# A change to a kernel

A Trainium2 kernel in Tile. Each change is traced through the code before it is run; then its result is given, and at the end why.

## The inputs

From the reference program:

~~~python
kernel_name = 'mk_gnn_resnorm_d4_gnn_r8_b444d9'
~~~

The reference program's inputs, by name, type and shape:

~~~text
x: float32 [12500, 128]
src: int32 [200000]
dst: int32 [200000]
edge_attr_32: float32 [200000, 32]
edge_attr_32_n2: float32 [200000, 32]
edge_attr_50: float32 [200000, 50]
edge_type_16: int32 [200000]
edge_weight: float32 [200000]
L0_gnn_fw1: float32 [50, 128]
L0_gnn_fb1: float32 [128]
L0_gnn_fw2: float32 [128, 128]
L0_gnn_fb2: float32 [128]
L0_gnn_aw1: float32 [128, 128]
L0_gnn_ab1: float32 [128]
L0_gnn_aw2: float32 [128, 128]
L0_gnn_ab2: float32 [128]
L0_gnn_ow1: float32 [128, 128]
L0_gnn_ob1: float32 [128]
L0_gnn_ow2: float32 [128, 128]
L0_gnn_ob2: float32 [128]
L2_gnn_W1: float32 [128, 128]
L2_gnn_b1: float32 [128]
L2_gnn_W2: float32 [128, 128]
L2_gnn_b2: float32 [128]
L3_gnn_weight: float32 [8, 128, 128]
L3_gnn_comp: float32 [16, 8]
L3_gnn_attn_w1: float32 [320, 128]
L3_gnn_attn_b1: float32 [128]
L3_gnn_attn_w2: float32 [128, 1]
L3_gnn_attn_b2: float32 [1]
L3_gnn_update: float32 [128, 128]
~~~

## The kernel

This version passes the check below. Parts that the changes do not touch are left out, as marked.

~~~python
from contextlib import ExitStack
import concourse.bass as bass
import concourse.tile as tile
from concourse import mybir
from concourse.masks import make_identity
from concourse._compat import with_exitstack
F32 = mybir.dt.float32
BF16 = mybir.dt.bfloat16
I32 = mybir.dt.int32
AF = mybir.ActivationFunctionType
OP = mybir.AluOpType
AX = mybir.AxisListType
PSUM = bass.MemoryType.PSUM
DRAM = bass.MemoryType.DRAM
P = 128
N = 12500
D = 128
E = 200000
NB = 98
NP = NB * P
NW = NP + P
GE = 512
J = GE // P
NG = -(-E // GE)
EP = NG * GE
T = NG * J
# ... lines 27 to 29 left out
K = 3
ZF = 18
# ... lines 32 to 37 stand in the diff
class Consts:
    def __init__(self, nc, pool):
        self.ident = pool.tile([P, P], F32, name="ident")
        make_identity(nc, self.ident)
        self.row = pool.tile([P, P], F32, name="row")
        nc.gpsimd.iota(self.row, pattern=[[1, P]], base=0, channel_multiplier=0,
                       allow_small_or_imprecise_dtypes=True)
        self.nodes = pool.tile([P, NB + 1], F32, name="nodes")
        nc.gpsimd.iota(self.nodes, pattern=[[P, NB + 1]], base=0, channel_multiplier=1,
                       allow_small_or_imprecise_dtypes=True)
        self.ones = pool.tile([P, P], F32, name="ones")
        nc.vector.memset(self.ones, 1.0)
        self.one_b = pool.tile([P, 1], BF16, name="one_b")
        nc.vector.memset(self.one_b, 1.0)
        self.eps = pool.tile([P, 1], F32, name="eps")
        nc.vector.memset(self.eps, EPS)
        self.before = pool.tile([P, P], BF16, name="before")
        nc.vector.tensor_scalar(self.before, self.row, self.nodes[:, 0:1], None, op0=OP.is_lt)
def bcast(ap, n, parts=P):
    return bass.AP(tensor=ap.tensor, offset=ap.offset, ap=[[0, parts], [1, n]])
def column(ap, n):
    return bass.AP(tensor=ap.tensor, offset=ap.offset, ap=[[1, n], [1, 1]])
# ... lines 60 to 65 left out
def load_const(nc, pool, ap, shape, name, queue=None):
# ... lines 67 to 71 left out
def last_group_of(b):
    g = 0
    while most_node(g + 1) < P * b - 0.5:
        g += 1
# ... lines 76 to 90 stand in the diff
            return wk.tile([P, 1], F32, name=tag, tag=tag)
        def by_group(tag):
            return ps.tile([P, NG], F32, name=tag, tag=tag)
        src = wk.tile([P, T], I32, name="src_in")
        dst = wk.tile([P, T], I32, name="dst_in")
        over = wk.tile([P, T], F32, name="over")
# ... lines 97 to 103 stand in the diff
        yield
        base = wk.tile([1, NG], F32, name="base_f")
        nc.vector.tensor_copy(base, self.base)
        pb = by_group("pb")
        nc.tensor.matmul(pb, c.ones[0:1, :], base, start=True, stop=True)
        step = wk.tile([1, NG], F32, name="step")
        nc.vector.memset(step, float(P))
# ... lines 111 to 116 stand in the diff
                                pb[:, :, None].to_broadcast([P, NG, J]), op=OP.subtract)
        yield
        most, least, good = one("most"), one("least"), one("good")
        nc.vector.tensor_reduce(most, self.drel, axis=AX.X, op=OP.max)
        yield
        whole, rest = E // P, E % P
# ... lines 123 to 126 left out
        nc.vector.scalar_tensor_tensor(good, least, 0.0, good, op0=OP.is_ge, op1=OP.mult)
        nc.vector.tensor_tensor(over.rearrange("p (g j) -> p g j", j=J),
                                self.drel.rearrange("p (g j) -> p g j", j=J),
                                px[:, :, None].to_broadcast([P, NG, J]), op=OP.subtract)
        yield
# ... lines 132 to 148 stand in the diff
        nc.vector.tensor_reduce(few, late, axis=AX.X, op=OP.min)
        gs = least_group_of(HALF)
        nc.vector.scalar_tensor_tensor(few, base[:, gs:gs + 1], P * HALF - 0.5, few, op0=OP.is_ge, op1=OP.mult)
        nc.vector.tensor_tensor(self.fits, few, fits_f, op=OP.mult)
def cols(g):
    return slice(g * J, (g + 1) * J)
def gather(nc, pool, table, idx, name="xg"):
# ... lines 156 to 161 left out
def one_hot(nc, c, pool, at, dtype, width=P, name="oh"):
    oh = pool.tile([P, J, width], dtype, name=name)
# ... lines 164 to 166 left out
def one_hots(nc, c, oh, at):
    for j in range(J):
        nc.vector.tensor_scalar(oh[:, j, :], c.row, at[:, j:j + 1], None, op0=OP.is_equal)
    return oh
def one_hot_weighted(nc, c, oh, at, weight):
    for j in range(J):
        nc.vector.tensor_scalar(oh[:, j, :], c.row, at[:, j:j + 1], weight[:, j:j + 1],
                                op0=OP.is_equal, op1=OP.mult)
    return oh
class Sums:
    def __init__(self, nc, pool, tag):
        self.nc, self.pool, self.tag, self.bank, self.n = nc, pool, tag, None, 0
    def of(self, x, oh):
        if self.n % 4 == 0:
            self.bank = self.pool.tile([P, 4, P], F32, name="pa", tag=self.tag)
        pa = self.bank[:, self.n % 4, :]
        self.n += 1
        for j in range(J):
# ... lines 185 to 203 stand in the diff
    nc.vector.tensor_tensor(eq, row.rearrange("p (j e) -> p j e", j=J),
                            col[:, :, None].to_broadcast([P, J, P]), op=OP.is_equal)
# ... lines 206 to 208 left out
    nc.vector.tensor_reduce(n, ahead, axis=AX.X, op=OP.add)
    off = pool.tile([P, J], F32, name="off")
    nc.vector.scalar_tensor_tensor(off, n, 0.0, past, op0=OP.is_gt, op1=OP.mult)
    to = pool.tile([P, J], I32, name="to")
    nc.vector.tensor_tensor(to, off, at, op=OP.add)
# ... lines 214 to 220 left out
def fill_zero(zero, acc, queue, part=None):
# ... lines 222 to 226 left out
    zero = pool.tile([P, NW // ZF], F32, name="zero")
# ... lines 228 to 230 left out
    def __init__(self, tc, c, x, pool, name):
        self.nc, self.c, self.x, self.pool, self.name = tc.nc, c, x, pool, name
# ... lines 233 to 254 left out
def kernel_body(ctx: ExitStack, tc: tile.TileContext, i, out):
    nc = tc.nc
    consts = ctx.enter_context(tc.tile_pool(name="consts", bufs=1))
    dram = ctx.enter_context(tc.tile_pool(name="dram", bufs=1, space=DRAM))
    c = Consts(nc, consts)
    ed = Edges(tc, c, i, consts)
    tables = [dram.tile([NW if n == 1 else NP, D], F32, name=f"table{n}") for n in range(3)]
    rel_table = dram.tile([NP * NREL, D], F32, name="rel_table")
    wrel_d = dram.tile([NREL, D * D], F32, name="wrel_d")
    upper, lower = (dram.tile([NW, D], F32, name=f"table1_{n}") for n in ("upper", "lower"))
# ... lines 265 to 270 stand in the diff
        setattr(w, n, load_const(nc, consts, i[f"L0_gnn_{n}"], shape, n, nc.scalar))
    w.ab1 = load_const(nc, consts, column(i["L0_gnn_ab1"], D), [P, 1], "ab1", nc.scalar)
    w.ab2 = load_const(nc, consts, bcast(i["L0_gnn_ab2"], D), [P, D], "ab2", nc.scalar)
    for n, shape in (("fw1", [NDF, D]), ("fw2", [D, D]), ("ow1", [D, D]), ("ow2", [D, D])):
# ... lines 275 to 283 left out
        def __init__(self, wk):
            self.comp = load_const(nc, wk, i["L3_gnn_compT"], [NBASIS, NREL], "comp", nc.scalar)
            self.flat = i["L3_gnn_weight"].rearrange("b d o -> b (d o)")
# ... lines 287 to 296 left out
    xp = ctx.enter_context(tc.tile_pool(name="xp", bufs=1))
    x = xp.tile([P, NB, D], F32, name="x")
    acc = xp.tile([P, NW], F32, name="acc")
# ... lines 300 to 303 left out
    def turn(ps, wk, b0, n, name):
        pt = ps.tile([P, 4, P], F32, name="pt")
        for b in range(n):
            nc.tensor.transpose(pt[:, b, :], x[:, b0 + b, :], c.ident)
        xt = wk.tile([P, 4, P], F32, name=name)
        nc.scalar.copy(xt[:, :n], pt[:, :n])
        return xt
# ... lines 311 to 315 left out
        po = ps.tile([P, 4, D], F32, name="po")
# ... lines 317 to 328 left out
        def load(k):
            if k < len(parts):
                b0, n = parts[k]
                xts[k] = wk.tile([P, 4, P], F32, name="xt", tag="xt", bufs=5)
                nc.sync.dma_start(xts[k][:, :n], i["xT"].rearrange("d (b n) -> d b n", n=P)[:, b0:b0 + n, :])
# ... lines 334 to 348 left out
                po = pos[k] = ps.tile([P, 4, D], F32, name="po", tag="po")
# ... lines 350 to 360 left out
        for _ in edges:
# ... lines 362 to 368 left out
    with tc.manual_schedule(), tc.tile_pool(name="n0", bufs=3) as wk, tc.tile_pool(name="prep", bufs=1) as fp, \
            tc.tile_pool(name="prep_ps", bufs=1, space=PSUM) as eps, tc.tile_pool(name="n0p", bufs=2, space=PSUM) as ps:
# ... lines 371 to 382 stand in the diff
        def __init__(self, starts):
            self.todo = {}
            self.starts = starts
        def stage(self, after, f):
            for b, s in self.starts.items():
                self.todo.setdefault(s + after, []).append((f, b))
        def run(self, s):
            for f, b in self.todo.pop(s, ()):
                f(b)
        @property
        def end(self):
            return max(self.todo, default=-1)
# ... lines 395 to 409 left out
    def row_block(table, b):
        return table[b * P:(b + 1) * P, :]
# ... lines 412 to 447 stand in the diff
        def b_add(b):
# ... lines 449 to 456 left out
        def b_store(b):
            if b >= HALF:
                nc.sync.dma_start(row_block(upper, b), x[:, b, :])
            if b < low_blocks:
                nc.sync.dma_start(row_block(lower, b), x[:, b, :])
        for after, f in ((11, b_store), (8, b_norm), (7, b_root), (6, b_add), (4, b_out), (3, b_silu),
# ... lines 463 to 474 stand in the diff
            n = min(SC, T - q * SC)
            t = small.tile([P, SC], I32, name="src_i", tag="src_i", bufs=2)
# ... lines 477 to 480 left out
        L1 = NG + 1
# ... lines 482 to 491 stand in the diff
                if s % 7 != 3 and s > 20 and fill:
                    a, k = fill.pop(0)
# ... lines 494 to 501 left out
            if (g := group(5)) is not None:
                pw = pws[g] = ps.tile([P, J, D], F32, name="pw", tag="pw", bufs=3)
                nc.tensor.matmul(pw, w.ones3, w.fb2, start=True, stop=False)
                h = hs.pop(g)
# ... lines 506 to 519 stand in the diff
                rows[g] = big("dt", dtype=I32)
                nc.sync.dma_start(rows[g].rearrange("p j e -> p (j e)"), i["src_r"][g:g + 1, :].to_broadcast([P, GE]))
                wins[g] = small.tile([P, D], F32, name="win", tag="win", bufs=8)
                table = upper if g >= low_groups else lower
                nc.sync.dma_start(wins[g], table[bass.ds(win_bases[g], P), :])
# ... lines 525 to 543 stand in the diff
                for j in range(J):
                    nc.tensor.matmul(pm[:, j, :], cnt[:, j, :], win, start=True, stop=True)
            if (g := group(4, L1)) is not None:
                oh = pairs.pop(g)[:, 0]
# ... lines 548 to 550 left out
                msg = gp.tile([P, J, D], F32, name="xg", tag="xg")
# ... lines 552 to 560 left out
            if t - 2 in relation_at:
                k = relation_at[t - 2]
# ... lines 563 to 578 stand in the diff
            nc.vector.tensor_tensor(ahead[:, j, :], eq[:, j, :], before, op=OP.mult)
        n = small.tile([P, J], F32, name="n_ahead", tag="n_ahead")
        nc.vector.tensor_reduce(n, ahead, axis=AX.X, op=OP.add)
        past = small.tile([P, J], F32, name="past", tag="past")
        nc.vector.tensor_scalar(past, at, -1.0, c.nodes[:, NB:NB + 1], op0=OP.mult, op1=OP.add)
        nc.vector.scalar_tensor_tensor(n, n, 0.0, past, op0=OP.is_gt, op1=OP.mult)
        to = small.tile([P, J], I32, name="to", tag="to", bufs=9)
        nc.vector.tensor_tensor(to, n, at, op=OP.add)
        return to
    def nodes_1(wk, small):
        nc.gpsimd.memset(acc[0:1, :], 0.0)
        parts = groups_of(NB, 4)
        loaded, mvs, rss = {}, {}, {}
# ... lines 592 to 598 stand in the diff
            load(q)
# ... lines 600 to 627 left out
                nc.scalar.dma_start(by_partition(tables[2])[:, b0:b0 + n, :], xs)
# ... lines 629 to 634 stand in the diff
        wrel = kp.tile([P, NREL, D], F32, name="wrel")
        for r in range(0, NREL, 4):
            nc.scalar.dma_start(wrel[:, r:r + 4, :], wrel_d[r:r + 4, :].rearrange("r (d o) -> d r o", d=D))
        def buffer(tag, bufs):
            return wk.tile([P, J, P], F32, name=tag, tag=tag, bufs=bufs)
        def part(tag, bufs=1):
            return small.tile([P, P], F32, name=tag, tag=tag, bufs=bufs)
        b2 = part("h")
# ... lines 643 to 649 stand in the diff
            t = bst[b]
# ... lines 651 to 686 left out
        def b_relations(b, r):
# ... lines 688 to 690 left out
            for k in (r, r + 4):
                pr = t[k] = ps.tile([P, 4, D], F32, name="pr", tag="pr", bufs=4)
# ... lines 693 to 699 stand in the diff
            if r:
                nc.vector.tensor_mul(acc[:, b * P:(b + 1) * P], nodes[:, 3, :], t.pop("deg"))
        for after, f in ((13, lambda b: b_rows(b, 8)), (12, lambda b: b_rows(b, 0)),
                         (11, lambda b: b_relations(b, 8)), (10, lambda b: b_relations(b, 0)),
# ... lines 704 to 729 stand in the diff
            s += 1
# ... lines 731 to 737 stand in the diff
            nc.vector.tensor_copy(t, acc[:, b * P:(b + 1) * P])
        def c_turn(b):
            t = nst[b]
            t["ps"] = ps.tile([P, P], F32, name="pr", tag="pr", bufs=4)
            nc.tensor.transpose(t["ps"], t.pop("a"), c.ident)
        def c_add(b):
            xb = x[:, b, :]
            nc.vector.scalar_tensor_tensor(xb, nst[b].pop("ps"), 0.0, xb, op0=OP.max, op1=OP.add)
# ... lines 746 to 750 left out
        def c_store(b):
            n = min(P, N - b * P)
# ... lines 753 to 759 stand in the diff
            n, to = att_done - until, ed.w[:, until:att_done]
            for r in range(NREL):
                one = small.tile([P, AC], F32, name="att", tag="att", bufs=2)[:, :n] if r else to
                nc.vector.tensor_scalar(one, ed.rel[:, until:att_done], float(r), alpha[:, r:r + 1],
                                        op0=OP.is_equal, op1=OP.mult)
                if r:
# ... lines 766 to 772 stand in the diff
            if (g := group(0)) is not None:
                xgs[g] = gather(nc, gp, rel_table, ed.at[:, cols(g)])
# ... lines 775 to 784 stand in the diff
    def attention_of_relations(kp, small, pn, alpha):
        ends = small.tile([2 * NREL, 1], I32, name="ends", tag="ends", bufs=1)
# ... lines 787 to 818 left out
    def filters(ps, wk, dt, h_name="h"):
# ... lines 820 to 825 left out
        pw = ps.tile([P, J, D], F32, name="pw")
        nc.tensor.matmul(pw, w.ones3, w.fb2, start=True, stop=False)
# ... lines 828 to 831 left out
        pw = filter_rows(ps, h)
# ... lines 833 to 835 left out
    def any_order(message, keys, key, accs, rows=None):
        with tc.tile_pool(name="gl", bufs=2) as ld, tc.tile_pool(name="gw", bufs=2) as wk, \
                tc.tile_pool(name="gps", bufs=1, space=PSUM) as ps, tc.For_i(0, NG, 1) as it:
            row = ld.tile([P, GE], I32, name="row")
            nc.sync.dma_start(row, keys[bass.ds(it, 1), :].to_broadcast([P, GE]))
            col = wk.tile([P, J], I32, name="col")
# ... lines 842 to 855 left out
        at = wk.tile([P, J], I32, name=f"at_{name}")
# ... lines 857 to 864 left out
    def collect(accs):
        with tc.tile_pool(name="kl", bufs=2) as ld, tc.tile_pool(name="kps", bufs=2, space=PSUM) as ps:
# ... lines 867 to 872 left out
                pt = ps.tile([P, n, P], F32, name="pt")
# ... lines 874 to 878 left out
        dst = pool.tile([P, T], I32, name="dst")
        nc.sync.dma_start(dst, i["dst_c"])
        less = pool.tile([P, T], F32, name="less")
        nc.vector.tensor_scalar(less, dst, 0.0, float(NP), op0=OP.is_lt, op1=OP.mult)
        nc.vector.tensor_tensor(dst, less, dst, op=OP.add)
        return dst
    def layer0_any():
        with tc.tile_pool(name="gz", bufs=1) as zp:
# ... lines 887 to 894 left out
        with tc.tile_pool(name="dk", bufs=1) as kp:
# ... lines 896 to 898 left out
        with tc.tile_pool(name="dk", bufs=1) as kp:
# ... lines 900 to 902 left out
            src = kp.tile([P, T], I32, name="src")
            nc.sync.dma_start(src, i["src_c"])
            any_order(message, i["src_r"], src, sums, ed.at)
        with tc.tile_pool(name="wr", bufs=2) as wk, tc.tile_pool(name="wrp", bufs=2, space=PSUM) as ps:
# ... lines 907 to 912 left out
        with tc.tile_pool(name="dk", bufs=1) as kp:
            any_order(message, i["dst_r"], load_dst(kp), general[1])
        collect(general[1])
        with tc.tile_pool(name="qw", bufs=1) as wk, tc.tile_pool(name="qh", bufs=3) as hot, tc.tile_pool(name="qps", bufs=1, space=PSUM) as ps:
# ... lines 917 to 924 left out
            pd = ps.tile([P, NB], F32, name="pd")
# ... lines 926 to 935 left out
        with tc.tile_pool(name="dk", bufs=1) as kp:
# ... lines 937 to 944 left out
        with tc.tile_pool(name="m0", bufs=3) as wk, tc.tile_pool(name="m0s", bufs=1) as sp, \
# ... lines 946 to 956 left out
        with tc.tile_pool(name="m1", bufs=3) as wk, tc.tile_pool(name="m1s", bufs=1) as sp:
# ... lines 958 to 968 left out
    def nodes2(alpha):
        with tc.tile_pool(name="m2", bufs=2) as wk, tc.tile_pool(name="m2s", bufs=1) as sp, \
# ... lines 971 to 996 left out
                po = ps.tile([P, 4, D], F32, name="po")
# ... lines 998 to 1013 left out
                    pu = ps.tile([P, D], F32, name="pu")
# ... lines 1015 to 1018 left out
                    tb = wk.tile([P, NREL, D], F32, name="tb")
# ... lines 1020 to 1033 left out
            pea = ps.tile([2 * DE, NREL], F32, name="pu")
# ... lines 1035 to 1044 left out
            ph = ps.tile([P, NREL], F32, name="po")
# ... lines 1046 to 1050 left out
            pl = ps.tile([NREL, 1], F32, name="pt")
# ... lines 1052 to 1067 left out
    def nodes3():
        with tc.tile_pool(name="m3s", bufs=1) as sp, tc.tile_pool(name="m3p", bufs=3, space=PSUM) as ps:
            norm = Norm(tc, c, x, sp, "norm3")
            for b0, n in groups_of(NB, 4):
                pt = ps.tile([P, 4, D], F32, name="pt")
# ... lines 1073 to 1077 left out
                whole = min(n, N // P - b0)
                nc.sync.dma_start(blocks(out[b0 * P:(b0 + whole) * P, :]), x[:, b0:b0 + whole, :])
# ... lines 1080 to 1085 stand in the diff
        layer1_any()
        nodes1()
        layer2_any()
        with tc.tile_pool(name="at", bufs=1) as ap:
# ... lines 1090 to 1092 left out
            nodes2(alpha)
            layer3_any(row_of, alpha)
# ... lines 1095 to 1101 stand in the diff
_AS_IS = ["edge_attr_32", "edge_attr_32_n2",
          "L0_gnn_fw1", "L0_gnn_fb1", "L0_gnn_fw2", "L0_gnn_fb2", "L0_gnn_aw1", "L0_gnn_ab1", "L0_gnn_aw2",
# ... lines 1104 to 1111 left out
    def columns(a):
        return a.reshape(NG, J, P).transpose(2, 0, 1).reshape(P, T)
# ... lines 1114 to 1120 left out
    src = padded(a["src"], EP, NP - 1)
# ... lines 1122 to 1131 left out
    arrays, args = {}, {}
    for name, a in laid_out(inputs).items():
        arrays[f"in_{name}"] = a
        args[name] = nc.dram_tensor(f"in_{name}", a.shape, mybir.dt.from_np(a.dtype),
                                    kind="ExternalInput").ap()
# ... lines 1137 to 1141 left out
~~~

## The check

Each version is built for the chip and then run in the instruction-level simulator with its race detector on. The run must end, and the outputs must be finite and agree with the reference within bounds. A version can fail by a data race, a semaphore race, a deadlock, NaN or inf, wrong values, a read of memory that it has not written, or a refusal by the build. The simulator fills memory that was never written with NaN and refuses most reads of bytes that still belong to an earlier tile. Tile gives a tile its slot at its first write; tiles of one tag take their slots in the order in which the code first writes them, while other ready work may be reordered; a deadlock over slots is found when the kernel is built. The race detector takes semaphore waits and drains, with what follows from them, as order. Queue order serves between TensorE's matmuls and transposes, except in the row-tile case below; on another engine it does not order a compute instruction's write after an earlier compute instruction's read, whatever the distance. It also counts as data races, when nothing orders them, two engines on one PSUM bank and 32-partition quadrant, reads included; two matmuls from different row tiles of one tiling mode into one bank and quadrant; and two Pool instructions in which different Q7 cores both read or both write the same 16 partitions, the cores being counted from each operand's start partition. A wait on an engine's compute instruction covers its earlier compute instructions. Most reads of SBUF or PSUM bytes last written under another tensor's name are refused, padding included.

## Change 1, to the kernel above

~~~diff
--- before.py
+++ after.py
@@ -32,6 +32,9 @@
 AC = 64
 RL = 8
 EPS = 1e-5
+HW = 5
+HS = 32
+HBATCHES = 12
 NREL = 16
 NBASIS = 8
 DE = 32
@@ -76,15 +79,48 @@
     return g
 def least_group_of(b):
     return min(NG - 1, -(-int(E * (P * b / N) ** 0.5) // GE) + AHEAD)
+def dense_plan():
+    def degree(e):
+        return E * E / (2 * N * max(e, 1))
+    def columns(c):
+        for k in (4, 2, 1):
+            inner = (HW - 1) * degree((c + k) * P)
+            if c % k == 0 and inner >= k * P + 5 * inner ** 0.5:
+                return k
+        return 0
+    batches, c = [], 0
+    for _ in range(HBATCHES):
+        first, units = c * P, []
+        while (k := columns(c)):
+            e = c * P
+            if N * (e * e - first * first) / E ** 2 + 4.5 * (e - first) ** 0.5 / degree(e) + 1 > HS - HW:
+                break
+            units.append((c, k))
+            c += k
+        batches.append(units)
+    whole = c // J * J
+    return [[(c, k) for c, k in units if c < whole] for units in batches], whole
+DENSE, HC = dense_plan()
+GH = HC // J
+HK = HBATCHES * HS // P
 class Edges:
     def __init__(self, tc, c, i, pool):
         self.nc, self.c, self.i = tc.nc, c, i
         self.at = pool.tile([P, T], I32, name="at")
-        self.w = pool.tile([P, T], F32, name="wgt")
-        self.rel = pool.tile([P, T], I32, name="rel")
         self.drel = pool.tile([P, T], F32, name="drel")
         self.base = pool.tile([1, NG], I32, name="base")
         self.fits = pool.tile([1, 1], I32, name="fits")
+        self.dense_at = pool.tile([P, HC], F32, name="dense_at")
+        self.dense_key = pool.tile([P, HC], F32, name="dense_key")
+        self.dense_lo = pool.tile([P, HC], F32, name="dense_lo")
+        self.dense_w = pool.tile([P, HC], F32, name="dense_w")
+        self.dense_base = pool.tile([1, HC], I32, name="dense_base")
+        self.dense_off = pool.tile([1, HC], I32, name="dense_off")
+    def load_more(self, pool, queue):
+        self.w = pool.tile([P, T], F32, name="wgt")
+        queue.dma_start(self.w, self.i["w_c"])
+        self.rel = pool.tile([P, T], I32, name="rel")
+        queue.dma_start(self.rel, self.i["rel_c"])
     def steps(self, wk, ps):
         nc, c, i = self.nc, self.c, self.i
         def one(tag):
@@ -97,7 +133,10 @@
         fits_f = wk.tile([1, 1], F32, name="fits_f")
         nc.sync.dma_start(dst, i["dst_c"])
         nc.sync.dma_start(self.base, i["dst_r"][:, 0:1].rearrange("g o -> o g"))
+        firsts = wk.tile([1, HC], I32, name="firsts")
+        nc.sync.dma_start(firsts, i["dst_r"].rearrange("g (j e) -> (g j) e", j=J)[:HC, 0:1].rearrange("c o -> o c"))
         nc.sync.dma_start(src, i["src_c"])
+        nc.sync.dma_start(self.dense_w, i["w_c"][:, :HC])
         late = wk.tile([1, NG], F32, name="late")
         nc.gpsimd.iota(late, pattern=[[1, NG]], base=AHEAD, channel_multiplier=0,
                        allow_small_or_imprecise_dtypes=True)
@@ -111,6 +150,33 @@
         nc.vector.tensor_tensor(step[:, :NG - 1], base[:, 1:], base[:, :NG - 1], op=OP.subtract)
         px = by_group("px")
         nc.tensor.matmul(px, c.ones[0:1, :], step, start=True, stop=True)
+        yield
+        first = wk.tile([1, HC], F32, name="first_f")
+        nc.vector.tensor_copy(first, firsts)
+        of_unit = wk.tile([1, HC], F32, name="of_unit")
+        of_batch = wk.tile([1, HC], F32, name="of_batch")
+        units = [u for batch in DENSE for u in batch]
+        for k in (4, 2, 1):
+            a = min((u[0] for u in units if u[1] == k), default=0)
+            n = sum(u[1] == k for u in units)
+            if n:
+                one_of = first[:, a:a + n * k].rearrange("o (u k) -> o u k", k=k)[:, :, 0:1]
+                nc.vector.tensor_copy(of_unit[:, a:a + n * k].rearrange("o (u k) -> o u k", k=k),
+                                      one_of.to_broadcast([1, n, k]))
+        pu = by_group("pu")[:, :HC]
+        nc.tensor.matmul(pu, c.ones[0:1, :], of_unit, start=True, stop=True)
+        nc.vector.tensor_copy(self.dense_base, of_unit)
+        yield
+        for batch in DENSE:
+            a, n = batch[0][0], sum(u[1] for u in batch)
+            nc.vector.tensor_copy(of_batch[:, a:a + n], first[:, a:a + 1].to_broadcast([1, n]))
+        nc.vector.tensor_tensor(of_batch, of_unit, of_batch, op=OP.subtract)
+        nc.vector.tensor_copy(self.dense_off, of_batch)
+        far, near = wk.tile([1, 1], F32, name="far"), wk.tile([1, 1], F32, name="near")
+        nc.vector.tensor_reduce(far, of_batch, axis=AX.X, op=OP.max)
+        nc.vector.tensor_reduce(near, of_batch, axis=AX.X, op=OP.min)
+        nc.vector.tensor_scalar(far, far, float(HS - HW), None, op0=OP.is_le)
+        nc.vector.scalar_tensor_tensor(far, near, 0.0, far, op0=OP.is_ge, op1=OP.mult)
         yield
         nc.vector.tensor_tensor(self.drel.rearrange("p (g j) -> p g j", j=J),
                                 dst.rearrange("p (g j) -> p g j", j=J),
@@ -132,17 +198,26 @@
         most2 = one("most2")
         nc.vector.tensor_reduce(most2, over, axis=AX.X, op=OP.max)
         nc.vector.scalar_tensor_tensor(good, most2, 0.0, good, op0=OP.is_le, op1=OP.mult)
+        yield
+        nc.vector.tensor_tensor(self.dense_at, dst[:, :HC], pu, op=OP.subtract)
+        most3, least3 = one("most3"), one("least3")
+        nc.vector.tensor_reduce(most3, self.dense_at, axis=AX.X, op=OP.max)
+        nc.vector.tensor_reduce(least3, self.dense_at, axis=AX.X, op=OP.min)
+        nc.vector.scalar_tensor_tensor(good, most3, HW - 0.5, good, op0=OP.is_le, op1=OP.mult)
+        nc.vector.scalar_tensor_tensor(good, least3, 0.0, good, op0=OP.is_ge, op1=OP.mult)
         pg = by_group("pb")
         nc.tensor.matmul(pg[0:1, 0:1], good, c.ones[:, 0:1], start=True, stop=True)
         yield
         hi = wk.tile([P, T], I32, name="node_hi")
         nc.vector.tensor_scalar(hi, src, 7, None, op0=OP.logical_shift_right)
+        nc.vector.scalar_tensor_tensor(self.dense_key, hi[:, :HC], float(HW), self.dense_at, op0=OP.mult, op1=OP.add)
         yield
         nc.vector.tensor_scalar(src, src, P - 1, None, op0=OP.bitwise_and)
+        nc.vector.tensor_copy(self.dense_lo, src[:, :HC])
         yield
         nc.vector.scalar_tensor_tensor(self.at, src, float(NB), hi, op0=OP.mult, op1=OP.add)
         yield
-        nc.vector.tensor_scalar(fits_f, pg[0:1, 0:1], P - 0.5, None, op0=OP.is_ge)
+        nc.vector.scalar_tensor_tensor(fits_f, pg[0:1, 0:1], P - 0.5, far, op0=OP.is_ge, op1=OP.mult)
         nc.vector.tensor_mul(late, late, late)
         nc.vector.scalar_tensor_tensor(late, late, N * (GE / E) ** 2, base, op0=OP.mult, op1=OP.is_ge)
         few = wk.tile([1, 1], F32, name="few")
@@ -185,19 +260,20 @@
             self.nc.tensor.matmul(pa, x[:, j, :], oh[:, j, :], start=j == 0, stop=j == J - 1)
         return pa
 class Bases:
-    def __init__(self, engine, ed, name):
-        self.engine, self.ed, self.name, self.of = engine, ed, name, {}
+    def __init__(self, engine, row, name, most=NP - 1):
+        self.engine, self.row, self.name, self.most, self.of, self.n = engine, row, name, most, {}, 0
     def __getitem__(self, g):
         if g not in self.of:
             a = g - g % RL
-            n = min(RL, NG - a)
-            regs = [self.engine.alloc_register(f"{self.name}{a}_{k}") for k in range(n)]
-            self.engine.load(regs, self.ed.base[0:1, a:a + n], bass_reorder=False)
-            self.of = {a + k: self.engine.snap(r, donate=True, min_val=0, max_val=NP - 1)
+            n = min(RL, self.row.shape[1] - a)
+            self.n += 1
+            regs = [self.engine.alloc_register(f"{self.name}{self.n}_{k}") for k in range(n)]
+            self.engine.load(regs, self.row[0:1, a:a + n], bass_reorder=False)
+            self.of = {a + k: self.engine.snap(r, donate=True, min_val=0, max_val=self.most)
                        for k, r in enumerate(regs)}
         return self.of[g]
-def add_window(nc, acc, pa, bases, g):
-    to = acc[:, bass.ds(bases[g], P)]
+def add_window(nc, acc, pa, bases, g, width=P):
+    to = acc[:, bass.ds(bases[g], width)]
     nc.vector.tensor_add(to, to, pa)
 def twins(nc, c, pool, row, col, at, past, dtype):
     eq = pool.tile([P, J, P], dtype, name="eq")
@@ -265,6 +341,7 @@
     table3 = dram.tile([NP, D], F32, name="table3")
     deg_d = dram.tile([1, NW], F32, name="deg_d")
     sums = [dram.tile([NW, D], F32, name=f"sums{k}") for k in range(K)]
+    counts, weights = (dram.tile([HBATCHES * P, NB * HS], F32, name=f"dense_{n}") for n in ("counts", "weights"))
     general = [[dram.tile([NW, D], F32, name=f"general{n}_{k}") for k in range(K)] for n in range(3)]
     w = Weights()
     for n, shape in (("aw1", [D, D]), ("aw2", [D, D])):
@@ -371,12 +448,10 @@
         nodes_in(wk, ps, fp, eps)
     for b0, n in reversed(groups_of(NB, 14)):
         nc.sync.dma_start(x[:, b0:b0 + n, :], i["x"].rearrange("p (b d) -> p b d", b=NB)[:, b0:b0 + n, :])
-    nc.sync.dma_start(ed.rel, i["rel_c"])
-    nc.sync.dma_start(ed.w, i["w_c"])
-    def finish_steps(last_step, first, apart):
+    def finish_steps(last_step, first, apart, lowest=0):
         at, free = {}, first
         for b in reversed(range(NB)):
-            free = at[b] = max(free, NG - 1 - last_group_of(b) + last_step)
+            free = at[b] = max(free, NG - 1 - max(lowest, last_group_of(b)) + last_step)
             free += apart
         return at
     class Blocks:
@@ -412,36 +487,40 @@
     def windows():
         with tc.manual_schedule():
             with tc.tile_pool(name="pa", bufs=3) as wk, tc.tile_pool(name="pas", bufs=4) as small, \
-                    tc.tile_pool(name="pps", bufs=2, space=PSUM) as ps:
-                layers_0_and_1(wk, small, ps)
+                    tc.tile_pool(name="pd", bufs=2) as dn, tc.tile_pool(name="pps", bufs=2, space=PSUM) as ps:
+                layers_0_and_1(wk, small, dn, ps)
+            with tc.tile_pool(name="pn", bufs=4) as wk, tc.tile_pool(name="pns", bufs=4) as small:
                 nodes_1(wk, small)
-            with tc.tile_pool(name="pb", bufs=3) as wk, tc.tile_pool(name="pbk", bufs=1) as kp, \
-                    tc.tile_pool(name="pbs", bufs=4) as small, tc.tile_pool(name="pbps", bufs=3, space=PSUM) as ps:
+            with tc.tile_pool(name="pb", bufs=2) as wk, tc.tile_pool(name="pbk", bufs=1) as kp, \
+                    tc.tile_pool(name="pbs", bufs=4) as small, tc.tile_pool(name="pbps", bufs=2, space=PSUM) as ps:
                 layers_2_and_3(wk, kp, small, ps)
-    def layers_0_and_1(wk, small, ps):
+    def dense_part(table, h, n):
+        return table.rearrange("(b p) f -> p b f", p=P)[:, :, h * HS:(h + n) * HS]
+    def layers_0_and_1(wk, small, dn, ps):
         low_groups = least_group_of(HALF)
         low_blocks = -(-int(most_node(low_groups - 1) + P + 1) // P)
-        zero = small.tile([P, NW // ZF], F32, name="zero", tag="zero", bufs=1)
-        nc.vector.memset(zero, 0.0)
+        dense = dn.tile([P, NB, HS], F32, name="dense", tag="dense", bufs=1)
+        nc.vector.memset(dense, 0.0)
+        zero = dense.rearrange("p h n -> p (h n)")[:, :NW // ZF]
         nc.sync.dma_start(upper[NP:], zero[:, :D])
         fill = [(a, k) for a in sums for k in range(ZF)]
         fixed = ps.tile([P, 4, P], F32, name="fixed", tag="fixed", bufs=1)
         before = fixed[:, 3, :]
         nc.vector.tensor_copy(before, c.before)
         group_sums = Sums(nc, ps, "pa")
-        first_bases = Bases(nc.vector, ed, "first")
+        first_bases = Bases(nc.vector, ed.base, "first")
         def big(tag, bufs=3, dtype=F32, shape=None):
             return wk.tile(shape or [P, J, P], dtype, name=tag, tag=tag, bufs=bufs)
         blk = Blocks(finish_steps(13, 0, 3))
         bst = {b: {} for b in range(NB)}
         def b_copy(b):
-            t = bst[b]["a"] = small.tile([P, P], F32, name="a", tag="a")
+            t = bst[b]["a"] = small.tile([P, P], F32, name="a", tag="a", bufs=2)
             nc.vector.tensor_copy(t, acc[:, b * P:(b + 1) * P])
             nc.vector.memset(acc[:, b * P:(b + 1) * P], 0.0)
         def b_hidden(b):
             nc.tensor.matmul(fixed[:, 0, :], w.ow1, bst[b].pop("a"), start=True, stop=True)
         def b_silu(b):
-            h = bst[b]["h"] = small.tile([P, P], F32, name="hb", tag="hb")
+            h = bst[b]["h"] = small.tile([P, P], F32, name="hb", tag="hb", bufs=2)
             nc.scalar.activation(h, fixed[:, 0, :], AF.Silu, bias=w.ob1)
         def b_out(b):
             nc.tensor.matmul(fixed[:, 1, :], bst[b].pop("h"), w.ow2, start=True, stop=True)
@@ -463,12 +542,12 @@
                          (1, b_hidden), (0, b_copy)):
             blk.stage(after, f)
         deg_row = acc[0:1, :]
-        win_bases = Bases(nc.sync, ed, "second")
-        deg_bases = Bases(nc.vector, ed, "degree")
+        win_bases = Bases(nc.sync, ed.base, "second")
+        deg_bases = Bases(nc.vector, ed.base, "degree")
         comp = small.tile([NBASIS, NREL], F32, name="comp", tag="comp", bufs=1)
         nc.scalar.dma_start(comp, i["L3_gnn_compT"])
         bases_of = i["L3_gnn_weight"].rearrange("b d o -> b (d o)")
-        relation_at = {40 + 8 * k: k for k in range(D * D // 512)}
+        relation_at = {14 + 3 * k: k for k in range(D * D // 512)}
         srcs = {}
         SC = 64
         def sources(q):
@@ -482,10 +561,11 @@
         dts, hs, xgs, ms, ohs, phs, pws, pas = ({} for _ in range(8))
         rows, wins, pairs, tos, pcs, cnts, pms, msgs, rel = ({} for _ in range(9))
         s = 0
-        while s < L1 + NG + 10 or s <= blk.end:
+        todo = DenseSteps(dn, ps, dense, L1 + 12)
+        while s < L1 + NG - GH + 10 or s <= blk.end or s <= todo.end:
             def group(stage, start=0):
                 g = NG - 1 - (s - start - stage)
-                return g if 0 <= g < NG else None
+                return g if (GH if start else 0) <= g < NG else None
             if (g := group(0)) is not None:
                 dts[g] = big("dt")[:NDF].rearrange("p j e -> p (j e)")
                 nc.sync.dma_start(dts[g], i["dfT"][:, g * GE:(g + 1) * GE])
@@ -506,14 +586,18 @@
                 for j in range(J):
                     nc.tensor.matmul(pw[:, j, :], h[:, j * P:(j + 1) * P], w.fw2, start=False, stop=j == J - 1)
             if (g := group(7)) is not None:
-                ohs[g] = big("oh", 4)
+                ohs[g] = big("oh")
                 one_hots(nc, c, ohs[g], ed.drel[:, cols(g)])
-                ms[g] = big("m")
+                ms[g] = big("m", 2)
                 nc.vector.tensor_mul(ms[g], pws.pop(g), xgs.pop(g))
             if (g := group(8)) is not None:
                 pas[g] = group_sums.of(ms.pop(g), ohs.pop(g))
             if (g := group(12)) is not None:
                 add_window(nc, acc, pas.pop(g), first_bases, g)
+            if (g := group(4, L1)) is not None:
+                cnts[g] = big("h")
+                nc.scalar.copy(cnts[g], pcs.pop(g))
+            todo.take(s)
             if (g := group(5, L1)) is not None:
                 add_window(nc, deg_row, fixed[0:1, 2, :], deg_bases, g)
             if (g := group(0, L1)) is not None:
@@ -525,19 +609,16 @@
                 if g * J // SC not in srcs:
                     sources(g * J // SC)
             if (g := group(2, L1)) is not None:
-                pair = pairs[g] = big("oh", 4, dtype=BF16, shape=[P, 2, J, P])
+                pair = pairs[g] = big("oh", dtype=BF16, shape=[P, 2, J, P])
                 one_hots(nc, c, pair[:, 0], ed.drel[:, cols(g)])
                 k = g * J % SC
-                tos[g] = twins_by_column(small, big("m"), pair[:, 1], rows.pop(g), before,
+                tos[g] = twins_by_column(small, big("m", 2), pair[:, 1], rows.pop(g), before,
                                          srcs[g * J // SC][:, k:k + J], ed.at[:, cols(g)])
             if (g := group(3, L1)) is not None:
                 oh, eq = pairs[g][:, 0], pairs[g][:, 1]
                 pc = pcs[g] = ps.tile([P, J, P], F32, name="pw", tag="pw", bufs=3)
                 for j in range(J):
                     nc.tensor.matmul(pc[:, j, :], oh[:, j, :], eq[:, j, :], start=True, stop=True)
-            if (g := group(5, L1)) is not None:
-                cnts[g] = big("h")
-                nc.scalar.copy(cnts[g], pcs.pop(g))
             if (g := group(6, L1)) is not None:
                 pm = pms[g] = ps.tile([P, J, D], F32, name="ph", tag="ph")
                 cnt, win = cnts.pop(g), wins.pop(g)
@@ -563,16 +644,134 @@
                 wt = rel[k]
                 rel[k] = pr = ps.tile([NREL, 512], F32, name="pa", tag="pa")
                 nc.tensor.matmul(pr, comp, wt, start=True, stop=True)
-            if t - 4 in relation_at:
-                k = relation_at[t - 4]
+            if t - 3 in relation_at:
+                k = relation_at[t - 3]
                 wr = big("h", shape=[NREL, 512])
                 nc.scalar.copy(wr, rel.pop(k))
                 nc.scalar.dma_start(wrel_d[:, k * 512:(k + 1) * 512], wr)
+            todo.give(s, fixed, deg_row)
             blk.run(s)
             s += 1
         for a, k in fill:
             fill_zero(zero, a, nc.sync, k)
         nc.sync.dma_start(deg_d, deg_row)
+    class DenseSteps:
+        def __init__(self, dn, ps, dense, s):
+            self.dn, self.ps, self.dense = dn, ps, dense
+            self.key = dn.tile([P, NB * HW], F32, name="dense_row", tag="dense_row", bufs=1)
+            nc.gpsimd.iota(self.key, pattern=[[1, NB * HW]], base=0, channel_multiplier=0,
+                           allow_small_or_imprecise_dtypes=True)
+            self.offs = Bases(nc.vector, ed.dense_off, "dense_off", HS - HW)
+            self.degs = Bases(nc.vector, ed.dense_base, "dense_deg")
+            self.rows = Bases(nc.sync, ed.dense_base, "dense_win")
+            self.taken, self.given = {}, {}
+            self.made, self.sums, self.ones = {}, {}, {}
+            self.chunk, self.line, self.turned, self.at, self.out = {}, {}, {}, {}, {}
+            for kind in (0, 1):
+                for b, units in enumerate(DENSE):
+                    k = 0
+                    while k < len(units):
+                        n = 2 if k + 1 < len(units) and units[k][1] + units[k + 1][1] <= 4 else 1
+                        for u in units[k:k + n]:
+                            self.later(self.given, s, self.make, kind, u)
+                            self.later(self.given, s + 1, self.multiply, kind, u)
+                            self.later(self.taken, s + 2, self.add, kind, u)
+                        k += n
+                        s += 1
+                    self.later(self.given, s + 2, self.store, kind, b)
+                    self.later(self.taken, s + 6, self.clear)
+                    s += 5
+                if kind == 0:
+                    start = s + 4
+            self.nodes = dn.tile([P, HK, D], F32, name="dense_x", tag="dense_x", bufs=1)
+            self.later(self.given, start - 3, self.load_rows)
+            for k, h in enumerate(reversed(range(NB))):
+                if h % 2:
+                    self.later(self.given, start + k, self.load, h - 1)
+                self.later(self.taken, start + k + 3, self.line_up, h)
+                self.later(self.given, start + k + 3, self.turn, h)
+                self.later(self.taken, start + k + 4, self.copy, h)
+                self.later(self.given, start + k + 5, self.product, h)
+                self.later(self.taken, start + k + 6, self.add_rows, h)
+            self.end = max(max(self.taken), max(self.given))
+        def later(self, when, s, f, *args):
+            when.setdefault(s, []).append((f, args))
+        def take(self, s):
+            for f, args in self.taken.pop(s, ()):
+                f(*args)
+        def give(self, s, fixed, deg_row):
+            self.row, self.deg_row = fixed[0:1, 0, :HW], deg_row
+            for f, args in sorted(self.given.pop(s, ()), key=lambda fa: fa[0] == self.make):
+                f(*args)
+        def tile(self, tag, n, dtype, bufs=4):
+            t = self.dn.tile([P, n * (4 // mybir.dt.size(dtype))], dtype, name=tag, tag=tag, bufs=bufs)
+            return t[:, :n]
+        def make(self, kind, unit):
+            c0, n = unit
+            dtype = F32 if kind else BF16
+            made = self.made[c0] = []
+            for col in range(c0, c0 + n):
+                lo = self.tile("dense_lo", P, dtype)
+                nc.vector.tensor_scalar(lo, c.row, ed.dense_lo[:, col:col + 1], None, op0=OP.is_equal)
+                hi = self.tile("dense_hi", NB * HW, dtype)
+                if kind:
+                    nc.vector.tensor_scalar(hi, self.key, ed.dense_key[:, col:col + 1], ed.dense_w[:, col:col + 1],
+                                            op0=OP.is_equal, op1=OP.mult)
+                else:
+                    nc.vector.tensor_scalar(hi, self.key, ed.dense_key[:, col:col + 1], None, op0=OP.is_equal)
+                made.append((lo, hi))
+            if not kind:
+                ones = self.ones[c0] = self.dn.tile([P, J, HW], BF16, name="dense_one", tag="dense_one", bufs=4)
+                for j in range(n):
+                    nc.vector.tensor_scalar(ones[:, j, :], c.row[:, :HW], ed.dense_at[:, c0 + j:c0 + j + 1], None,
+                                            op0=OP.is_equal)
+        def multiply(self, kind, unit):
+            c0, n = unit
+            pk = self.sums[c0] = self.ps.tile([P, NB * HW], F32, name="pw", tag="pw", bufs=3)
+            for j, (lo, hi) in enumerate(self.made.pop(c0)):
+                nc.tensor.matmul(pk, lo, hi, start=j == 0, stop=j == n - 1)
+        def add(self, kind, unit):
+            c0, n = unit
+            to = self.dense[:, :, bass.ds(self.offs[c0], HW)]
+            nc.vector.tensor_tensor(to, to, self.sums.pop(c0).rearrange("p (h n) -> p h n", n=HW), op=OP.add)
+            if not kind:
+                ones = self.ones.pop(c0)
+                for j in range(n):
+                    nc.tensor.matmul(self.row, c.one_b, ones[:, j, :], start=j == 0, stop=j == n - 1)
+                add_window(nc, self.deg_row, self.row, self.degs, c0, HW)
+        def store(self, kind, b):
+            nc.sync.dma_start((weights if kind else counts)[b * P:(b + 1) * P, :],
+                              self.dense.rearrange("p h n -> p (h n)"))
+        def clear(self):
+            nc.vector.memset(self.dense, 0.0)
+        def load_rows(self):
+            for b, units in enumerate(DENSE):
+                k = b * HS % P
+                nc.sync.dma_start(self.nodes[k:k + HS, b * HS // P, :],
+                                  lower[bass.ds(self.rows[units[0][0]], HS), :])
+        def load(self, h):
+            self.chunk[h // 2] = self.dn.tile([P, HBATCHES, 2, HS], F32, name="dense_in", tag="dense_in")
+            nc.sync.dma_start(self.chunk[h // 2].rearrange("p b h n -> p b (h n)"), dense_part(counts, h, 2))
+        def line_up(self, h):
+            self.line[h] = self.dn.tile([P, HBATCHES, HS], F32, name="dense_line", tag="dense_line")
+            nc.scalar.copy(self.line[h], self.chunk[h // 2][:, :, h % 2, :])
+            if h % 2 == 0:
+                self.chunk.pop(h // 2)
+        def turn(self, h):
+            line = self.line.pop(h).rearrange("p b n -> p (b n)")
+            pt = self.turned[h] = self.ps.tile([P, HK, P], F32, name="pa", tag="pa")
+            for k in range(HK):
+                nc.tensor.transpose(pt[:, k, :], line[:, k * P:(k + 1) * P], c.ident)
+        def copy(self, h):
+            self.at[h] = self.dn.tile([P, HK, P], F32, name="dense_t", tag="dense_t")
+            nc.scalar.copy(self.at[h], self.turned.pop(h))
+        def product(self, h):
+            at = self.at.pop(h)
+            po = self.out[h] = self.ps.tile([P, D], F32, name="pa", tag="pa")
+            for k in range(HK):
+                nc.tensor.matmul(po, at[:, k, :], self.nodes[:, k, :], start=k == 0, stop=k == HK - 1)
+        def add_rows(self, h):
+            nc.vector.tensor_add(x[:, h, :], x[:, h, :], self.out.pop(h))
     def twins_by_column(small, ahead, eq, row, before, src, at):
         for j in range(J):
             nc.vector.tensor_scalar(eq[:, j, :], row[:, j, :], src[:, j:j + 1], None, op0=OP.is_equal)
@@ -592,7 +791,7 @@
         def load(q):
             if q < len(parts):
                 b0, n = parts[q]
-                loaded[q] = [gp.tile([P, J, D], F32, name="xg", tag="xg")[:, :n] for _ in range(K)]
+                loaded[q] = [wk.tile([P, J, D], F32, name=f"sum{k}", tag=f"sum{k}")[:, :n] for k in range(K)]
                 for k in range(K):
                     nc.sync.dma_start(loaded[q][k], by_partition(sums[k])[:, b0:b0 + n, :])
         for q in range(3):
@@ -629,6 +828,7 @@
     def layers_2_and_3(wk, kp, small, ps):
         def const(ap, shape, name):
             return load_const(nc, kp, ap, shape, name, nc.scalar)
+        ed.load_more(kp, nc.scalar)
         w1, w2 = const(i["L2_gnn_W1T"], [D, D], "w1"), const(i["L2_gnn_W2T"], [D, D], "w2")
         bias = const(bcast(i["L2_gnn_b1"], D), [P, D], "bias")
         up = const(i["L3_gnn_update"], [D, D], "up")
@@ -643,7 +843,7 @@
         nc.scalar.dma_start(b2, bcast(i["L2_gnn_b2"], D))
         nc.gpsimd.tensor_add(bias, bias, b2)
         nodes = ps.tile([P, 4, P], F32, name="nodes", tag="nodes", bufs=1)
-        blk = Blocks(finish_steps(11, 0, 3))
+        blk = Blocks(finish_steps(7, 0, 3, GH))
         bst = {b: {} for b in range(NB)}
         into = rel_table.rearrange("(p b r) d -> b p r d", r=NREL, p=P)
         def b_turn(b):
@@ -693,7 +893,7 @@
                 nc.tensor.matmul(pr, t["x3"], wrel[:, k:k + 4, :], start=True, stop=True)
         def b_rows(b, r):
             t = bst[b]
-            tb = wk.tile([P, 8, D], F32, name="tb", tag="tb")
+            tb = wk.tile([P, 8, D], F32, name="tb", tag="tb", bufs=3)
             nc.scalar.copy(tb[:, 0:4, :], t.pop(r))
             nc.vector.tensor_copy(tb[:, 4:8, :], t.pop(r + 4))
             nc.sync.dma_start(into[b][:, r:r + 8, :], tb)
@@ -704,26 +904,43 @@
                          (9, b_turned_again), (8, b_again), (7, b_norm), (6, b_root), (5, b_leak), (3, b_out),
                          (2, b_parts), (1, b_turned), (0, b_turn)):
             blk.stage(after, f)
-        third, group_sums = Bases(nc.vector, ed, "third"), Sums(nc, ps, "pa")
+        third, group_sums = Bases(nc.vector, ed.base, "third"), Sums(nc, ps, "pa")
         rows_done = T
         def relation_rows(until):
             nonlocal rows_done
             nc.vector.scalar_tensor_tensor(ed.at[:, until:rows_done], ed.at[:, until:rows_done], float(NREL),
                                            ed.rel[:, until:rows_done], op0=OP.mult, op1=OP.add)
             rows_done = until
+        dense_sums = ps.tile([P, HBATCHES, HS], F32, name="dense_sums", tag="dense_sums", bufs=1)
+        dense_rows = Bases(nc.vector, ed.dense_base, "dense_third")
+        chunks = {}
+        def load_dense(h):
+            chunks[h // 2] = wk.tile([P, HBATCHES, 2, HS], F32, name="dense_w_in", tag="dense_w_in", bufs=3)
+            nc.sync.dma_start(chunks[h // 2].rearrange("p b h n -> p b (h n)"), dense_part(weights, h, 2))
+        load_dense(NB - 2)
+        load_dense(NB - 4)
+        def dense_step(s):
+            h = NB - 1 - s
+            if h >= 0:
+                if h % 2 and h >= 5:
+                    load_dense(h - 5)
+                nc.tensor.matmul(dense_sums, x[:, h, :], chunks[h // 2][:, :, h % 2, :], start=s == 0, stop=h == 0)
+            elif 0 <= (b := -h - 3) < HBATCHES:
+                add_window(nc, acc, dense_sums[:, b, :], dense_rows, DENSE[b][0][0], HS)
         ohs, xgs, pas = {}, {}, {}
         s = 0
-        while s < NG + 11 or s <= blk.end:
+        while s < NG - GH + 7 or s <= blk.end:
             def group(stage):
                 g = NG - 1 - (s - stage)
-                return g if 0 <= g < NG else None
+                return g if GH <= g < NG else None
             if (g := group(0)) is not None:
                 xgs[g] = gather(nc, gp, tables[2], ed.at[:, cols(g)])
-                ohs[g] = one_hot_weighted(nc, c, buffer("oh", 8), ed.drel[:, cols(g)], ed.w[:, cols(g)])
+                ohs[g] = one_hot_weighted(nc, c, buffer("oh", 5), ed.drel[:, cols(g)], ed.w[:, cols(g)])
             if (g := group(2)) is not None:
                 pas[g] = group_sums.of(xgs.pop(g), ohs.pop(g))
-            if (g := group(10)) is not None:
+            if (g := group(6)) is not None:
                 add_window(nc, acc, pas.pop(g), third, g)
+            dense_step(s)
             if s % 16 == 0 and s >= 32 and (g := NG - 1 - (s - 16)) > 0:
                 relation_rows(g * J)
             blk.run(s)
@@ -731,7 +948,7 @@
         relation_rows(0)
         alpha = kp.tile([P, NREL], F32, name="alpha")
         attention_of_relations(kp, small, nodes, alpha)
-        blk = Blocks(finish_steps(11, 0, 1))
+        blk = Blocks(finish_steps(7, 0, 1))
         nst = {b: {} for b in range(NB)}
         def c_copy(b):
             t = nst[b]["a"] = part("a", 2)
@@ -753,7 +970,7 @@
             nc.sync.dma_start(out[b * P:b * P + n, :], x[:n, b, :])
         for after, f in ((6, c_store), (5, c_norm), (4, c_root), (3, c_add), (1, c_turn), (0, c_copy)):
             blk.stage(after, f)
-        fourth, group_sums = Bases(nc.vector, ed, "fourth"), Sums(nc, ps, "pa")
+        fourth, group_sums = Bases(nc.vector, ed.base, "fourth"), Sums(nc, ps, "pa")
         att_done = T
         def attention(until):
             nonlocal att_done
@@ -766,7 +983,7 @@
                     nc.vector.tensor_add(to, to, one)
             att_done = until
         s = 0
-        while s < NG + 11 or s <= blk.end:
+        while s < NG + 7 or s <= blk.end:
             def group(stage):
                 g = NG - 1 - (s - stage)
                 return g if 0 <= g < NG else None
@@ -775,10 +992,10 @@
             if (g := group(1)) is not None:
                 if g * J < att_done:
                     attention(max(0, att_done - AC))
-                ohs[g] = one_hot_weighted(nc, c, buffer("oh", 8), ed.drel[:, cols(g)], ed.w[:, cols(g)])
+                ohs[g] = one_hot_weighted(nc, c, buffer("oh", 5), ed.drel[:, cols(g)], ed.w[:, cols(g)])
             if (g := group(2)) is not None:
                 pas[g] = group_sums.of(xgs.pop(g), ohs.pop(g))
-            if (g := group(10)) is not None:
+            if (g := group(6)) is not None:
                 add_window(nc, acc, pas.pop(g), fourth, g)
             blk.run(s)
             s += 1
@@ -1080,6 +1297,10 @@
                 if whole < n:
                     nc.sync.dma_start(out[N // P * P:N, :], x[:N % P, N // P, :])
     def any_edges():
+        with tc.tile_pool(name="gf", bufs=1) as fp:
+            ed.load_more(fp, nc.sync)
+            any_layers()
+    def any_layers():
         layer0_any()
         nodes0()
         nc.vector.memset(acc, 0.0)
@@ -1095,7 +1316,7 @@
         nodes3()
     fits = nc.values_load(ed.fits[0:1, 0:1], min_val=0, max_val=1)
     with tc.If(fits > 0) as arm:
-        with tc.tile_pool(name="xg", bufs=14) as gp:
+        with tc.tile_pool(name="xg", bufs=7) as gp:
             windows()
     with arm.Else():
         any_edges()
~~~

### Trace

**1. The diff in order.**
- Constants HW=5, HS=32, HBATCHES=12. `dense_plan` gives DENSE and HC; then GH and HK=3.
- `Edges`: six new [.., HC] tiles. `w` and `rel` move to `load_more`.
- `steps`: two more DMAs, a `pu` tile in `prep_ps`, `far`/`near`, and further fits conditions.
- `Bases` takes a row and a maximum; `add_window` takes a width.
- DRAM tables `counts` and `weights`; `finish_steps` gets `lowest`; pools change, with a new `dn`.
- `layers_0_and_1`: `zero` becomes a view of `dense`. Slot counts fall, stage 5's copy moves to stage 4, and `todo.take`/`todo.give` are inserted.
- `DenseSteps`: PSUM tags `pw` and `pa`, and `fixed[0:1, 0, :HW]`.
- `layers_2_and_3`: `dense_sums`, with pool `pbps` cut to 2. The `any_edges` arm loads `w` and `rel` itself.

**2. The plan's numbers.** NG=391, T=1564. degree(c·128)=12500/c, so inner=50000/(c+k).
- k=4 needs inner ≥ 638, so it holds to c+4=76. k=2 needs about 349.5, to c+2=142. k=1 needs about 198.4, to c+1=251.
- The batch limit is 0.00512(c²−f²)+0.00407·c·sqrt(c−f)+1 ≤ 27. With f=0, c=68 gives 26.96 and stays; c=72 breaks.
- Batches then start at 0, 72, 100, 122, 140, 156, 171, 184, 196, 208, 219, 230, and the last ends at 240.
- HC=240 and GH=60. All twelve batches are non-empty, so `batch[0][0]` is legal, and HC fits the 391 columns of `pu`.

**3. Prep.** `of_unit` is filled for all three k ranges: 0..75, 76..141, 142..239. `of_batch` is covered likewise. `pu` adds one bank to `prep_ps`: pb, px, pu make 3. The pool `n0p` has 2 buffers per tag and shows only tag `po`; its other tags, if any, are left out. `dense_at` reads one PSUM operand and one SBUF operand on VectorE, which is legal.

**4. PSUM in the first window phase.** `fixed` 1, `pa` 2, `pw` 3, `ph` 2: eight banks. Is `pw` short with `pk` added? An iteration allocates one `pc` and at most two `pk`. The next one first copies `pc` (`group(4, L1)`), then `todo.take` adds the `pk` tiles, and only then allocates again. Three slots suffice. `pk` is 490 fp32, 1960 bytes, within a bank.

**5. Tag `pa`.** Kind 0 takes 18+7+6+5+8+8+7+6+6+6+6+5=88 steps plus 12·5, so `start`=404+148+4=556. The last relation uses `pa` at t=14+93+2 and is done well before that. In the node loop `pt` and `po` are each alive for one iteration and freed in `take`: two slots.

**6. SBUF.** `dn` holds about 38 KB (dense 12544, `dense_hi` 4·1960, `dense_in` 2·3072, and others). `w`/`rel` (12.5 KB), seven `xg` buffers (14 KB) and several others shrink. The full total cannot be formed.

**7. Store and clear.** The last unit of a batch is made at s−1, multiplied at s and added in take(s+1). Store is in give(s+2), clear in take(s+6), and the next batch's first add in take(s+7). Clear therefore falls between the two. `zero` is a view of `dense`, and the 54 fills begin after s=20, long before the first add; Tile orders those accesses.

**8. The shared `fixed` bank.** The give step sets `self.row, self.deg_row = fixed[0:1, 0, :HW], deg_row`. `b_hidden` uses the same slot: `nc.tensor.matmul(fixed[:, 0, :], w.ow1, ...)`, and `nc.scalar.activation(h, fixed[:, 0, :], AF.Silu, bias=w.ob1)` reads it two steps later. Are all blocks past silu when the first dense row is written?
- `blk = Blocks(finish_steps(13, 0, 3))`. For b=0, `while most_node(g + 1) < P * b - 0.5` compares with −0.5 and stops at g=0. So at[0] ≥ 390−0+13=403. The spacing of 3 does not push it: the top block starts near step 18, and 97·3 more is near 309.
- Block 0: `b_copy` at 403, `b_hidden` at 404, `b_silu` at 406, `b_out` at 407.
- `todo = DenseSteps(dn, ps, dense, L1 + 12)` with `L1 = NG + 1`=392 starts at 404. Units (0,4) and (4,4) sum to 8, so n=1. Make is in give(404), multiply in give(405), add in take(406).
- In iteration 406, `todo.take(s)` stands mid-loop and `blk.run(s)` at its end. So `add` comes first, with `nc.tensor.matmul(self.row, c.one_b, ones[:, j, :], start=j == 0, stop=j == n - 1)`, and `b_silu(0)` follows.

The first row matmul therefore overwrites partition 0, columns 0..4, of block 0's hidden result before silu reads it. Tile orders the accesses as the code writes them, so there is no race; silu simply reads the later writer's data.

**9. Does anything save those five elements?** The group opens with `start`, so the counts replace the hidden values rather than add to them. No second `b_hidden` for block 0 follows. The start at L1+12 does protect `acc`: `b_copy` clears block 0 at 403 before `add_window` on `deg_row` at 406. It does not cover silu at 406.

**10. Size of the error.** `fixed[:, 0, :]` is [hidden, node], so hidden channel 0 of nodes 0..4 is replaced. Cumulative edges to node v go as E·sqrt(v/N), so node 0 owns about 1789 edges. The first four columns are 512 edges, nearly all to node 0. Hidden channel 0 of node 0 becomes about 512 instead of its own sum, and nodes 1..4 get about 0. Through `ow2` this changes the whole row of x for node 0. `b_store` writes that row to `lower`, and layer 1 reads it for every edge of node 0, which spreads the change over many source nodes. The value stays finite.

**11. The other places.** In `layers_2_and_3`: pa 2, nodes 1, pr 4, dense_sums 1 make eight banks. The `dense_sums` matmuls run s=0..97, each before block h is rewritten (at[97] ≥ 7, spacing 3). Windows are added at s=100..111, before blocks 0..2 are taken. `load_rows` at 553 comes after block 0's store at 414, and all 384 rows of `nodes` are written. Tag `h` keeps three live tiles and `wr` is freed by its DMA. Lines 600 to 627, where the layer-1 sum meets x, are left out.

**12. Weighing.** No deadlock, race or unwritten read was found in the printed lines. The fault in step 8 occurs on every schedule, because program order fixes it: the count row displaces block 0's hidden channel 0 just before silu. The build should accept the kernel, the run should end, and the outputs should be finite. The forecast is a mismatch in values, centred on node 0 and its neighbours. The remaining doubt is whether the check's bounds are loose enough to admit it, or whether unseen space totals refuse the build first.

Verdict before the run: it gives wrong values (chance of passing: 14 in 100).

### Result

The version deadlocked.

~~~text
DeadlockException: Deadlock detected!
Tile dt_17367 (needed by I-17368, InstDMACopy from kernel.py::605) is waiting for a slot of tag 'dt' (without tag= or offset=, a tile's tag is its name) of pool 'pa' (bufs=3); all of that tag's slots are held by dt_17228, dt_17272, dt_17317.
Tile oh_17321 (needed by I-17322, InstTensorScalarPtr from kernel.py::244) is waiting for a slot of tag 'oh' (without tag= or offset=, a tile's tag is its name) of pool 'pa' (bufs=3); all of that tag's slots are held by oh_17232, oh_17276, oh_17302.
If the tiles on a line above must be live at the same time, raise bufs= for their tag or give some of them another tag.
  line 1359, in kernel: with tile.TileContext(nc) as tc:
~~~

## Trying a fix

The trace missed this. Both waiting tiles are layer 1's: "dt" is `rows[g]` of `group(0, L1)`, and oh_17321 is the pair of `group(2, L1)`. A pair lives until the degree matmuls of stage 4. These write `fixed`, after `twins_by_column` has read `before` in the same bank, so the newest pair needs three slots: its own, oh_17276 and oh_17232. By the id count oh_17302 is layer 0's stage-7 tile, freed only by stage 8 one iteration later. With `L1 = NG + 1`, t=4 is s=NG+5 while stage 7 runs to NG+6: four tiles, three slots. dt_17367 follows, because its slots wait for the stalled twins. `big("oh", 4)` becoming `big("oh")` set it off. Keep the phases apart: t=4 must come at NG+7 or later. `L1 = NG + 3` costs no SBUF and also moves the first dense row from 406 to 408, past `b_silu(0)`, which mends step 8.

~~~diff
--- before.py
+++ after.py
@@ -558,5 +558,5 @@
             nc.scalar.copy(f[:, :n], t[:, :n])
             srcs[q] = f
-        L1 = NG + 1
+        L1 = NG + 3
         dts, hs, xgs, ms, ohs, phs, pws, pas = ({} for _ in range(8))
         rows, wins, pairs, tos, pcs, cnts, pms, msgs, rel = ({} for _ in range(9))
~~~

At s=NG+6 layer 0 writes its last one-hot tile while layer 1 has only two pairs; stage 8 frees it at NG+7 before the third pair is needed, so three slots suffice. Layer 1 starts later, so its window loads and degree sums still follow the block stores and clears. No tile grows. Slots of tags whose lines are left out, the relation tiles or an unseen fault in the dense part could still fail. Chance of passing: 66 in 100.

The patched version passed the check.

The run confirms that `L1 = NG + 3` cures the deadlock with three `oh` slots; the patched version was not run on a chip. It gives up two iterations of overlap between layers 0 and 1 and keeps the rest of the change. The pass fits the dense row's move to 408, but that was not tested alone. That the stage-4 degree matmuls write `fixed` was read from `add_window`; their own lines are left out.

## Why change 1 failed

The message reports waits for slots: a tile whose tag has all its slots held waits until one is released. If the uses that would release a slot must themselves come after the waiting tile's write, the wait never ends, and the build reports a deadlock. Here the degree matmuls come after the twins of the new pair, and stage 8's matmuls come after those degree matmuls in the code. Before the change the fourth `oh` slot covered the layer boundary, where one layer 0 tile and three pairs are live together.

On a chip. The build stops while the instructions are being ordered, so no program exists and nothing reaches a chip.

The trace in hindsight. No step visited tag `oh`. Step 1 noted "Slot counts fall", but slots were counted only for `pw` in step 4, `pa` in step 5 and `h` in step 11; step 12 then found "No deadlock" without that count, and its forecast that "The build should accept the kernel" was false. Printed code would have shown where the two users of the tag meet.

Step 8's arithmetic recounts correctly: block 0's `b_hidden` at 404, `b_silu` at 406, and the first row matmul in `todo.take(406)` ahead of it. But it was ranked first although the build stops earlier, so the wrong values were not run. The patched version does not have it: the later `L1` moves that first `add` to 408.

To carry over. When a change lowers `bufs` on a tag that two overlapping pipeline stages share, count the live tiles at the iterations where both hold or allocate tiles, including tiles whose last read stands later in the loop body than the new allocation.
